# A change to a kernel

A Trainium2 kernel in raw Bass. Each change is traced through the code before it is run; then its result is given, and at the end why.

## The inputs

The reference program's inputs, by name, type and shape:

~~~text
x: float32 [2, 1024, 256]
ctx_1024: float32 [2, 77, 256]
mask_1x1xSxS2_ik0: int32 [1, 1, 1024, 77]
L0_xattn_Wq: float32 [256, 256]
L0_xattn_bq: float32 [256]
L0_xattn_Wk: float32 [256, 256]
L0_xattn_bk: float32 [256]
L0_xattn_Wv: float32 [256, 256]
L0_xattn_bv: float32 [256]
L0_xattn_Wo: float32 [256, 256]
L0_xattn_bo: float32 [256]
L0_ffn_norm_g: float32 [256]
L0_ffn_norm_b: float32 [256]
L0_ffn_slot_g: float32 [256]
L0_ffn_slot_b: float32 [256]
L0_ffn_scale: float32 [1]
L0_ffn_slot_embeds: float32 [16, 64, 256]
L0_ffn_Wg: float32 [16, 256, 512]
L0_ffn_bg: float32 [16, 512]
L0_ffn_Wu: float32 [16, 256, 512]
L0_ffn_bu: float32 [16, 512]
L0_ffn_Wd: float32 [16, 512, 256]
L0_ffn_bd: float32 [16, 256]
L1_xattn_Wq: float32 [256, 256]
L1_xattn_bq: float32 [256]
L1_xattn_Wkv: float32 [256, 512]
L1_xattn_bkv: float32 [512]
L1_xattn_Wproj: float32 [256, 256]
L1_xattn_bproj: float32 [256]
L1_ffn_P_w: float32 [64, 256]
L1_ffn_U1: float32 [12, 64]
L1_ffn_U2: float32 [12, 64]
L1_ffn_U3: float32 [12, 64]
L1_ffn_W1: float32 [12, 1024, 256]
L1_ffn_W2: float32 [12, 256, 1024]
L1_ffn_b2: float32 [12, 256]
~~~

## The kernel

This version passes the check below. Parts that the changes do not touch are left out, as marked.

~~~python
from contextlib import ExitStack, contextmanager
import concourse.bass as bass
from concourse import mybir
ALU = mybir.AluOpType
ACT = mybir.ActivationFunctionType
AX = mybir.AxisListType
F32 = mybir.dt.float32
BF16 = mybir.dt.bfloat16
I32 = mybir.dt.int32
U32 = mybir.dt.uint32
P = 128
B = 2
N = 1024
D = 256
# ... lines 15 to 24 left out
BANK = 512
# ... lines 26 to 36 left out
E0, SL, F0 = 16, 64, 512
NS = E0 * SL
CS = NS // P
KF = F0 // P
E1, HID = 12, 1024
TOP = 3
LT = (B * N * TOP + E1 * (P - 1)) // P
# ... lines 44 to 46 left out
HH = HID // 2
KQ = KH // 2
RING = 4
DIGIT = 32
AR = 4
GR = 3
QUAD = 4
EP = 32
EARLY = 7
# ... lines 56 to 59 left out
def wait(eng, sem, value):
    if isinstance(value, int) and value <= 0:
        return
    eng.wait_ge(sem, value)
def before(j, s, n, slots=2):
    return (j, s - n) if s >= n else (j - 1, s - n + slots)
def after(j, s, n, slots=2):
# ... lines 67 to 89 left out
def build(nc, t, out):
# ... lines 91 to 93 left out
    h_rows = [nc.dram_tensor(f"h_d{c}", (B * N, HH), F32, kind="Internal").ap() for c in range(2)]
    h_d = [a.rearrange("(i p) h -> i p h", p=P) for a in h_rows]
# ... lines 96 to 99 left out
    def sb(stack, name, shape, dt=F32):
        return stack.enter_context(nc.sbuf_tensor(name, shape, dt))
# ... lines 102 to 119 left out
    with ctx:
        X = sb(ctx, "X", [P, B, NT, D])
        ident = sb(ctx, "ident", [P, P])
        ones = sb(ctx, "ones", [1, P])
# ... lines 124 to 139 left out
        TT = B * NT
# ... lines 141 to 156 left out
        def slot_loads(act):
            act.dma_start(SE[:, :, :], t["m_se"].rearrange("(c p) d -> p c d", p=P)).then_inc(loaded_se, 16)
            for place, n in zip((sgains[:, 0], sgains[:, 1], gains[:, 0], gains[:, 1]), ("m_sg", "m_sb", "m_ng", "m_nb")):
                act.dma_start(place, t[n].partition_broadcast(P)).then_inc(loaded_gains, 16)
            act.dma_start(scl[:, :], t["m_scale"].partition_broadcast(P)).then_inc(loaded_gains, 16)
# ... lines 162 to 184 left out
        def norm_factors(a, n, twice=False):
            var = sem(a + "var")
            inv = sem(a + "inv")
            def begin(dve):
                me, ve, mo, vo = (stats[:, 0:n, i] for i in (1, 2, 4, 5))
                dve.memset(mhalf[:, 0:n], -0.5).then_inc(var, 1)
                dve.tensor_tensor(mean[:, 0:n], me, mo, ALU.add).then_inc(var, 1)
                dve.tensor_tensor(mdif[:, 0:n], me, mo, ALU.subtract).then_inc(var, 1)
                dve.tensor_tensor(veps[:, 0:n], ve, vo, ALU.add).then_inc(var, 1)
# ... lines 194 to 202 left out
                dve.tensor_scalar(veps[:, 0:n], vars_[:, 0:n], scale, offset, ALU.mult, ALU.add).then_inc(var, 1)
# ... lines 204 to 209 left out
        def slot_embeddings():
# ... lines 211 to 228 left out
            def affine(pool):
# ... lines 230 to 234 left out
                pool.tensor_tensor(SE[:, :, :], SE[:, :, :], sgains[:, 1:2, :].to_broadcast([P, CS, D]),
                                   ALU.add).then_inc(se_ready, 1)
# ... lines 237 to 242 left out
            def scalar(act, banks):
                act.wait_ge(se_mm, 1)
                for k in range(KD):
                    act.activation(seT[:, k, :], banks[:, k, :], ACT.Copy).then_inc(seT_ready, 1)
                act.wait_ge(seT_ready, KD)
            return vector, tensor, scalar, affine
        def attention(a, layer, masked, first=False, prefetch=None):
            _, Wk, Wv, Wq, Wo, bkc, bqc, bvr = att[layer]
            st = ExitStack()
            with st:
# ... lines 253 to 284 left out
                with nc.Block() as block:
                    @block.sync
                    def _(sp):
                        if first:
                            later_loads = input_loads(sp)
                        sp.dma_start(bob[:, :], t[a + "bo"].partition_broadcast(P)).then_inc(bob_ld, 16)
# ... lines 291 to 322 left out
                    def _(dve):
                        if first:
                            dve.memset(ones[:, :], 1.0).then_inc(ones_ready, 1)
# ... lines 326 to 333 left out
                        for m in range(KD):
                            dve.tensor_scalar(kT[:, m, :], psA[:, m, 0:B * S2], bkc[:, m:m + 1], SCALE,
                                              ALU.add, ALU.mult).then_inc(kv_sb, 1)
# ... lines 337 to 350 left out
                        if masked:
# ... lines 352 to 355 left out
                            dve.tensor_scalar(cap[:, :, :], cap[:, :, :], NEG, None, ALU.add).then_inc(cap_step, 1)
# ... lines 357 to 400 left out
                with nc.Block() as block:
# ... lines 402 to 411 left out
                    def _(dve):
# ... lines 413 to 455 left out
                        def residual(j, s, u):
                            dve.wait_ge(y_mm, u + 1)
                            dve.wait_ge(xb_ready, u + 1)
                            dve.tensor_tensor(X[:, s, j], psP[:, 1, 0:D], X[:, s, j], ALU.add).then_inc(y_done, 1)
# ... lines 460 to 482 left out
                    def _(pool):
                        pool.wait_ge(bob_ld, 16)
                        with pool.Fori(0, NT) as j:
                            for s in range(B):
                                pool.wait_ge(xn_ready, B * j + s + 1)
                                pool.tensor_tensor(X[:, s, j], X[:, s, j], bob[:, :], ALU.add).then_inc(xb_ready, 1)
                    @block.scalar
                    def _(act):
# ... lines 491 to 495 left out
                        def queries(j, s, u):
                            act.wait_ge(q_mm, u + 1)
                            wait(act, s_mm, NG * (u - 1))
                            for m in range(KD):
                                ins = act.activation(qT[:, s, m, :], psA[:, 1, m * P:(m + 1) * P], ACT.Identity,
                                                     bias=bqc[:, m:m + 1])
# ... lines 502 to 507 left out
                        def probs_T(j, s, u, g):
# ... lines 509 to 512 left out
                            act.activation(pT[:, s, full[0]:full[-1] + 1, :].rearrange("p c n -> p (c n)"),
                                           psP[:, g % 2 if g < 2 else 1, 0:len(full) * P], ACT.Copy).then_inc(pT_ready, 1)
                            for c in cs:
                                if CHR[c] < P:
                                    act.activation(pT[0:CHR[c], s, c, :],
                                                   psP[0:CHR[c], 1, (c - cs[0]) * P:(c - cs[0] + 1) * P],
                                                   ACT.Copy).then_inc(pT_ready, 1)
# ... lines 520 to 644 left out
        def soft_mixture():
            st = ExitStack()
            with st:
                L = sb(st, "m_L", [P, B, NT, NS])
                nmax = sb(st, "m_nmax", [P, B, NT])
                slT = sb(st, "m_slT", [P, KD, B, NS])
                wg = sb(st, "m_wg", [P, RING, KD, F0])
# ... lines 652 to 658 stand in the diff
                wg_ld = [sem(f"m_wg_ld{i}") for i in range(RING)]
                b_ld = sem("m_b_ld")
                begin, end, power = norm_factors("m_", TT, twice=True)
                def load_expert(sp, e, s):
# ... lines 663 to 669 stand in the diff
                    rest = slT[:, 1].rearrange("p b n -> p (b n)")
                    tn, xw = (rest[:, i * B * D:(i + 1) * B * D].rearrange("p (b d) -> p b d", b=B) for i in range(2))
# ... lines 672 to 674 left out
                    psT = ps(pre, "m_psT", [P, B, BANK])
# ... lines 676 to 692 left out
                    with nc.Block() as block:
                        @block.sync
                        def _(sp):
                            sp.dma_start(bgu[:, 0], t["m_bgT"]).then_inc(b_ld, 16)
                            sp.dma_start(bgu[:, 1], t["m_buT"]).then_inc(b_ld, 16)
                            for e in range(RING):
# ... lines 699 to 739 left out
                        def _(pool):
                            gain = Chain(pool, xl_step, B)
                            def affine(j, s, u):
# ... lines 743 to 746 left out
                                pool.tensor_tensor(xw[:, s], tn[:, s], gains[:, 1, :], ALU.add).then_inc(xl_ready, 1)
# ... lines 748 to 793 left out
                        def _(act):
                            def input_T(j, s, u):
# ... lines 796 to 799 left out
                                act.activation(XL[:, s, j, 0:D], xw[:, s, :], ACT.Copy).then_inc(xl_copy, 1)
                            def logits(j, s, u):
                                act.wait_ge(l_mm, u + 1)
                                act.activation(L[:, s, j, :], psL[:, s, :], ACT.Copy).then_inc(l_copy, 1)
# ... lines 804 to 811 left out
                            for b in range(B):
                                act.wait_ge(cb_mm, b + 1)
                                act.activation(cb[:, b, :], psL[:, 0, :], ACT.Copy).then_inc(cb_ready, 1)
                            act.wait_ge(cb_ready, B)
                mid = ExitStack()
                with mid:
# ... lines 818 to 827 left out
                    with nc.Block() as block:
# ... lines 829 to 853 left out
                        def _(act):
# ... lines 855 to 857 left out
                            for b in range(B):
# ... lines 859 to 868 left out
                                for k in range(KD):
                                    act.wait_ge(sl_mm, KD * b + k + 1)
                                    act.activation(slT[:, k, b, :].rearrange("p (h n) -> p h n", n=BANK),
                                                   acc[:, 2 * k:2 * k + 2, :], ACT.Copy).then_inc(slT_ready, 1)
# ... lines 873 to 899 left out
                with post:
# ... lines 901 to 905 left out
                    h_ready = sem("m_h_ready")
                    eo_mm = sem("m_eo_mm")
                    eo_ready = sem("m_eo_ready")
                    eo_moved = [sem(f"m_eo_moved{i}") for i in range(2)]
                    with exps:
                        TOK = B * SL
                        gt = sb(exps, "m_gt", [P, 2, KF, TOK])
                        up = sb(exps, "m_up", [P, 2, KF, TOK])
                        eo = sb(exps, "m_eo", [P, 2, D])
                        psG = ps(exps, "m_psG", [P, 2, 2, KF * TOK])
                        psE = ps(exps, "m_psE", [P, 2, BANK])
                        with nc.Block() as block:
                            def experts(eng, body):
                                for s in range(RING):
                                    body(s, 0, s)
                                with eng.Fori(1, E0 // RING - 1) as q:
                                    for s in range(RING):
                                        body(RING * q + s, q, s)
                                for s in range(RING):
                                    body(E0 - RING + s, E0 // RING - 1, s)
# ... lines 926 to 932 stand in the diff
                                        fetch(RING * q + s, q, s)
                            @block.tensor
                            def _(pe):
                                def gate_up(e, q, s):
                                    pe.wait_ge(wg_ld[s], 64 * q + 64)
                                    wait(pe, gu_read, 2 * (e - 1))
                                    for i, w in enumerate((wg, wu)):
                                        for f in range(KF):
                                            for k in range(KD):
                                                mm = pe.matmul(psG[:, s % 2, i, f * TOK:(f + 1) * TOK],
# ... lines 943 to 946 left out
                                def down(e, q, s):
# ... lines 948 to 957 stand in the diff
                                    down(e, q, s)
                                gate_up(0, 0, 0)
                                experts(pe, body)
                            @block.vector
                            def _(dve):
                                def biases(e, s):
                                    for i, dst in enumerate((gt, up)):
                                        dve.wait_ge(gu_mm, 2 * e + i + 1)
                                        wait(dve, eo_mm, e - 1)
                                        dve.tensor_tensor(
                                            dst[:, s % 2], psG[:, s % 2, i, :].rearrange("p (f n) -> p f n", f=KF),
                                            bgu[:, i, e, :].unsqueeze(2).to_broadcast([P, KF, TOK]), ALU.add
                                            ).then_inc(gu_read, 1)
                                def gated(e, s):
                                    dve.wait_ge(g_act, e + 1)
# ... lines 973 to 1000 stand in the diff
                                    for s in range(2):
                                        e = 2 * j + s
                                        pool.wait_ge(eo_ready, e + 1)
                                        for b in range(B):
                                            pool.dma_start(eos[s * SL:(s + 1) * SL, b, j, :],
                                                           eo[b * SL:(b + 1) * SL, s, :]).then_inc(eo_moved[s], 16)
                                for s in range(2):
                                    pool.wait_ge(eo_moved[s], 32 * (E0 // 2))
                    comb = ExitStack()
                    with comb:
# ... lines 1011 to 1015 left out
                        psY = ps(comb, "m_psY", [P, B, BANK])
# ... lines 1017 to 1023 left out
                        with nc.Block() as block:
                            @block.scalar
                            def _(act):
                                def exponent(j, s, u):
                                    wait(act, ec_mm, u - 1)
                                    wait(act, cy_step, u - 1)
                                    act.activation(ec[:, s, :], L[:, s, j, :], ACT.Exp, bias=nmax[:, s, bass.ds(j, 1)],
# ... lines 1031 to 1037 left out
                            def _(pe):
# ... lines 1039 to 1045 left out
                                def outputs(j, s, u):
                                    pe.wait_ge(ecT_ready, u + 1)
                                    wait(pe, cy_done, u - 1)
                                    for c in range(CS):
                                        mm = pe.matmul(psY[:, s, 0:D], ecT[:, s, c, :], eos[:, s, c, :],
                                                       start=c == 0, stop=c == CS - 1)
                                    mm.then_inc(cy_mm, 1)
# ... lines 1053 to 1059 left out
                            def _(dve):
# ... lines 1061 to 1065 left out
                                def residual(j, s, u):
# ... lines 1067 to 1071 left out
                                    dve.scalar_tensor_tensor(X[:, s, j], psY[:, s, 0:D], rdc[:, s:s + 1], X[:, s, j],
                                                             ALU.mult, ALU.add).then_inc(cy_done, 1)
# ... lines 1074 to 1087 left out
        def top3_mixture(W, W1, W2, w1_ld, w2_ld, load_w1_part):
            st = ExitStack()
            Xf = X[:, :, :, :].rearrange("p b t d -> p (b t) d")
            begin, end, power = norm_factors("f_", TT)
            with st:
# ... lines 1093 to 1096 left out
                late = [W[:, c * WH + EARLY * KD * HH:(c + 1) * WH] for c in range(2)]
                carved = [0]
                def carve(n):
                    carved[0] += n
                    assert carved[0] <= (E1 - EARLY) * KD * HH
                    return late[1][:, carved[0] - n:carved[0]]
# ... lines 1103 to 1111 stand in the diff
                allone = sb(st, "f_allone", [P, P])
                tokid = sb(st, "f_tokid", [P, 2, TT, TOP])
# ... lines 1114 to 1131 left out
                at_row = carve(AR * TOP * P // 2).bitcast(BF16).rearrange("p (a k n) -> p a k n", a=AR, k=TOP)
                at_eq = carve(AR * TOP * LT // 2).bitcast(BF16).rearrange("p (a k n) -> p a k n", a=AR, k=TOP)
                at_tile = carve(AR * TOP * LT).bitcast(BF16).rearrange("p (a k d n) -> p a k d n", a=AR, k=TOP, d=2)
                def over(v):
                    return v.unsqueeze(2).to_broadcast([P, TT, E1])
                def pick(dve, one, r, h):
                    for k in range(TOP):
# ... lines 1139 to 1141 left out
                        one.step(dve.scalar_tensor_tensor(eq, eq, -float(E1),
                                                          iota[:, 0:E1].unsqueeze(1).to_broadcast([P, TT, E1]),
                                                          ALU.mult, ALU.add))
# ... lines 1145 to 1248 left out
                with rt:
# ... lines 1250 to 1255 left out
                    psT = ps(rt, "f_psT", [P, 2, BANK])
# ... lines 1257 to 1277 left out
                    with nc.Block() as block:
                        @block.sync
                        def _(sp):
                            sp.dma_start(Pw[:, :, :], t["f_PwT"].rearrange("(k p) a -> p k a", p=P)).then_inc(ld, 16)
                            sp.dma_start(U[:, :], t["f_UT"]).then_inc(ld, 16)
                            sp.dma_start(iota[:, :], t["c_iota"].partition_broadcast(P)).then_inc(ld, 16)
# ... lines 1284 to 1331 left out
                        def _(act):
# ... lines 1333 to 1337 left out
                            def addresses(j, s, u):
                                act.wait_ge(a_mm, u + 1)
                                wait(act, z_mm, u - 1)
                                act.activation(aT[:, s % 2, :], psA[:, s % 2, 0:P], ACT.Copy).then_inc(a_ready, 1)
# ... lines 1342 to 1391 left out
                SUMS = 2 * TT
                def landed(n, slot, ring):
                    return 16 * len([i for i in range(n) if i % ring == slot])
                main = ExitStack()
                with main:
                    xTk = sb(main, "f_xTk", [P, LT, KD, P])
                    y_part = xTk[:, :, :, :].rearrange("p i k n -> p i (k n)")
                    ring = sb(main, "f_ring", [P, QUAD, HH])
                    po, hg = ring, ring
                    spent = att[1][0][:, :, :, :].rearrange("p w k d -> p (w k d)")
                    hs = spent[:, 0:2 * HH].rearrange("p (s h) -> p s h", s=2)
# ... lines 1403 to 1406 left out
                    last = W[:, 0:TT * TOP * D].rearrange("p (i k d) -> p i k d", k=TOP, d=D)
                    diag = y_part[:, 0:TT // 2 * TOP // 2, :].rearrange("p i (h n) -> p (i h) n", n=P)
# ... lines 1409 to 1420 stand in the diff
                    exp_ready = sem("f1_exp_ready")
                    chosen_ready = sem("f2_chosen_ready")
# ... lines 1423 to 1427 left out
                    list_ready = sem("f2_list_ready")
                    b2_clear = sem("f_b2_clear")
                    b2_ld = sem("f_b2_ld")
# ... lines 1431 to 1433 left out
                    b_mm = sem("f_b_mm")
                    b_done = sem("f_b_done")
# ... lines 1436 to 1438 left out
                    h_mm = sem("f1_h_mm")
                    po_ready = sem("f_po_ready")
                    po_stored = [sem(f"f_po_stored{i}") for i in range(QUAD)]
                    g_ld = [sem(f"f_g_ld{i}") for i in range(GR)]
                    s_step = sem("f_s_step")
                    hs_ready = sem("f_hs_ready")
                    hs_stored = [sem(f"f_hs_stored{i}") for i in range(2)]
# ... lines 1446 to 1453 left out
                    last_ld = [sem(f"f_last_ld{i}") for i in range(TT // 2)]
                    last_mm = sem("f_last_mm")
# ... lines 1456 to 1467 stand in the diff
                                wait(pool, xT_mm, i - QUAD + 1)
                                fetch(xg[:, i % QUAD, :], xn_d, toks[:, 0, i:i + 1], xg_ld[i % QUAD])
                            def all_products(c):
                                for s in range(QUAD):
# ... lines 1472 to 1483 stand in the diff
                            def hidden(m):
                                wait(pool, hT_mm, m - QUAD + 1)
# ... lines 1486 to 1492 stand in the diff
                            for i in range(LT):
                                tokens(i)
                            pool.wait_ge(list_ready, 1)
# ... lines 1496 to 1506 stand in the diff
                            for u in range(TT, SUMS):
                                for k in range(TOP):
                                    behind.append((u, k))
# ... lines 1510 to 1522 stand in the diff
                                if i >= QUAD:
# ... lines 1524 to 1527 left out
                        def _(pe):
                            def turn_tokens(i):
                                pe.wait_ge(xg_ld[i % QUAD], 16 * (i // QUAD + 1))
                                wait(pe, xT_ready, i - 1)
                                for k in range(KD):
                                    mm = pe.transpose(psT[:, i % 2, k * P:(k + 1) * P],
                                                      xg[:, i % QUAD, k * P:(k + 1) * P], ident[:, :])
                                mm.then_inc(xT_mm, 1)
                            def expand(n):
                                c, i = divmod(n, LT)
                                e = pe.value_load(owner[0:1, 0, i:i + 1], min_val=0, max_val=E1 - 1)
                                if c == 1:
                                    pe.wait_ge(w1_ld[1], e * 16 + 16)
# ... lines 1541 to 1545 left out
                                mm.then_inc(h_mm, 1)
                            def turn_weights():
                                pe.wait_ge(dwb_ready, 1)
                                for q in range(TT * EP // P):
                                    mm = pe.transpose(psD[:, q * P:(q + 1) * P],
                                                      dwb[:, q * P // EP:(q + 1) * P // EP, :].rearrange("p t e -> p (t e)"),
                                                      ident[:, :])
                                mm.then_inc(dwT_mm, 1)
                            def bias(i):
# ... lines 1555 to 1562 stand in the diff
                                wait(pe, hT_ready, m - 1)
                                for k in range(KQ):
# ... lines 1565 to 1567 left out
                            def contract(m):
                                c, i = divmod(m, LT)
                                e = pe.value_load(owner[0:1, 1, i:i + 1], min_val=0, max_val=E1 - 1)
                                pe.wait_ge(w2_ld[c], e * 16 + 16)
                                pe.wait_ge(hT_ready, m + 1)
                                if m >= 2:
                                    pe.wait_ge(ya_ready, min(m - 1, LT))
                                    wait(pe, yo_ready, m - 1 - LT)
                                for k in range(KQ):
                                    mm = pe.matmul(psY[:, m % 2, 0:D], hT[:, m % 2, k, :], W2[c][:, e, k, :],
                                                   start=k == 0, stop=k == KQ - 1)
                                mm.then_inc(y_mm, 1)
                            pe.wait_ge(w1_ld[0], 16 * E1)
                            turn_tokens(0)
                            for i in range(LT):
# ... lines 1583 to 1585 left out
                                if i == COUNT_AT:
                                    count(pe, psN, chosen_ready, count_mm)
                                if i == DWT_AT:
                                    turn_weights()
# ... lines 1590 to 1599 stand in the diff
                                    turn_hidden(m + 1)
                                contract(m)
                            pe.wait_ge(diag_ready, TT // 2 * TOP)
                            for i in range(1, TT, 2):
# ... lines 1604 to 1606 left out
                                for k in range(TOP):
                                    mm = pe.matmul(sum_banks[n % 4][:, 0:D], diag[:, n * TOP + k, :], last[:, i, k, :],
# ... lines 1609 to 1611 left out
                        def _(act):
                            def tokens_T(i):
                                act.wait_ge(xT_mm, i + 1)
                                act.activation(xTk[:, i].rearrange("p k n -> p (k n)"), psT[:, i % 2, 0:KD * P],
                                               ACT.Copy).then_inc(xT_ready, 1)
                            def products(n):
                                act.wait_ge(h_mm, n + 1)
                                wait(act, po_stored[n % QUAD], 16 * (n // QUAD))
                                act.activation(po[:, n % QUAD, :], psH[:, n % 2, :], ACT.Copy).then_inc(po_ready, 1)
# ... lines 1621 to 1625 left out
                            def first_part(i):
                                act.wait_ge(y_mm, i + 1)
                                act.activation(y_part[:, i, :], psY[:, i % 2, 0:D], ACT.Copy).then_inc(ya_ready, 1)
# ... lines 1629 to 1644 left out
                            for m in range(TILES):
# ... lines 1646 to 1650 left out
                                if 0 <= d < TT // 2 * TOP:
                                    i, k = 2 * (d // TOP) + 1, d % TOP
                                    act.wait_ge(yo_ready, DIAG_AT - 2)
                                    act.activation(diag[:, d, :], ident[:, :], ACT.Copy, scale=wt[:, 1, k, i:i + 1]
                                                   ).then_inc(diag_ready, 1)
                            for i in range(TT):
                                act.wait_ge(o_ready, i + 1)
                                act.dma_start(out_tiles[i], Xf[:, i, :]).then_inc(stored, 16)
                            act.wait_ge(stored, 16 * TT)
                        @block.vector
                        def _(dve):
# ... lines 1662 to 1675 left out
                            one.step(dve.tensor_tensor(den[:, :, :], wt[:, :, 0, :], wt[:, :, 1, :], ALU.add))
                            one.step(dve.tensor_tensor(den[:, :, :], den[:, :, :], wt[:, :, 2, :], ALU.add))
# ... lines 1678 to 1682 left out
                            for k in range(TOP):
                                one.step(dve.tensor_tensor(tmp[:, k], hot[:, 1, k], over(wt[:, 2, k, :]), ALU.mult),
                                         hold=False)
                            one.hold()
                            one.step(dve.tensor_tensor(tmp[:, 0], tmp[:, 0], tmp[:, 1], ALU.add))
                            one.step(dve.tensor_tensor(dwb[:, :, 0:E1], tmp[:, 0], tmp[:, 2], ALU.add))
# ... lines 1689 to 1703 stand in the diff
                            sums = Chain(dve, s_step, 2 * SUMS)
                            def combine(u):
                                i = u % TT
                                dve.wait_ge(g_ld[u % GR], 16 * TOP * (u // GR + 1))
                                wait(dve, hs_stored[u % 2], 16 * (u // 2))
                                h = hs[:, u % 2, :]
                                sums.step(dve.tensor_scalar(h, g[u // TT][:, u % GR, 0, :], wt[:, 0, 0, i:i + 1], None, ALU.mult))
                                sums.step(dve.scalar_tensor_tensor(h, g[u // TT][:, u % GR, 1, :], wt[:, 0, 1, i:i + 1], h,
                                                                   ALU.mult, ALU.add))
# ... lines 1713 to 1719 stand in the diff
                                m = LT + i
                                dve.wait_ge(y_mm, m + 1)
                                dve.wait_ge(ya_ready, i + 1)
                                wait(dve, yo_stored[i % QUAD], 16 * (i // QUAD))
                                dve.tensor_tensor(yo[:, i % QUAD, :], psY[:, m % 2, 0:D], y_part[:, i, :], ALU.add
                                                  ).then_inc(yo_ready, 1)
                            def weighted(i, k):
# ... lines 1727 to 1730 left out
                                dve.scalar_tensor_tensor(Xf[:, i, :], last[:, i, k, :], wt[:, 1, k, i:i + 1], Xf[:, i, :],
                                                         ALU.mult, ALU.add).then_inc(o_step if k < TOP - 1 else o_ready, 1)
                            def summed(i):
                                dve.wait_ge(last_mm, i // 2 + 1)
                                dve.tensor_tensor(Xf[:, i, :], sum_banks[i // 2 % 4][:, 0:D], Xf[:, i, :], ALU.add
                                                  ).then_inc(o_ready, 1)
                            for i in range(0, TT, 2):
                                weighted(i, 0)
                                if i >= 2:
                                    summed(i - 1)
                                for k in range(1, TOP):
                                    weighted(i, k)
                            summed(TT - 1)
                        @block.sync
                        def _(sp):
                            def store(n):
                                c, i = divmod(n, LT)
                                sp.wait_ge(po_ready, n + 1)
                                sp.dma_start(p1_d[c][i], po[:, n % QUAD, :]).then_inc(po_stored[n % QUAD], 16)
                            def load_w2(c, e):
                                wait(sp, w2_ld[c], 16 * e)
                                sp.dma_start(W2[c][:, e], t["f_W2T"][e][:, c * KQ:(c + 1) * KQ, :]).then_inc(w2_ld[c], 16)
# ... lines 1753 to 1776 stand in the diff
                            for i in range(TT):
                                s = i % (TT // 2)
# ... lines 1779 to 1787 left out
        w1_ld = [sem(f"f_w1_ld{c}") for c in range(2)]
        w2_ld = [sem(f"f_w2_ld{c}") for c in range(2)]
        def load_w1_part(sp, c, e):
            sp.dma_start(W1[c][:, e], t["f_W1T"][e][:, c * HH:(c + 1) * HH].rearrange("(k p) h -> p k h", p=P)
                         ).then_inc(w1_ld[c], 16)
        def load_w1(sp):
            for c in range(2):
                for e in range(E1 if c == 0 else EARLY):
                    load_w1_part(sp, c, e)
        with stage():
            attention("a1_", 1, False, prefetch=load_w1)
        with stage():
            top3_mixture(W, W1, W2, w1_ld, w2_ld, load_w1_part)
# ... lines 1801 to 1863 left out
~~~

## The check

Each version is built for the chip and then run in the instruction-level simulator with its race detector on. The run must end, and the outputs must be finite and agree with the reference within bounds. A version can fail by a data race, a semaphore race, a deadlock, NaN or inf, wrong values, a read of memory that it has not written, or a refusal by the build. The simulator fills memory that was never written with NaN and refuses most reads of bytes that still belong to an earlier tile.

## Change 1, to the kernel above

~~~diff
--- before.py
+++ after.py
@@ -652,7 +652,7 @@
                 wu = sb(st, "m_wu", [P, RING, KD, F0])
                 wd = sb(st, "m_wd", [P, RING, KF, D])
                 bgu = sb(st, "m_bgu", [P, 2, E0, KF])
-                bdr = sb(st, "m_bdr", [1, RING, D])
+                bdb = sb(st, "m_bdb", [P, RING, D])
                 tok = ExitStack()
                 XL = sb(tok, "m_XL", [P, B, NT, D + 1])
                 cb = sb(tok, "m_cb", [P, B, NS])
@@ -663,7 +663,7 @@
                     sp.dma_start(wg[:, s], t["m_Wg"][e].rearrange("(k p) f -> p k f", p=P)).then_inc(wg_ld[s], 16)
                     sp.dma_start(wu[:, s], t["m_Wu"][e].rearrange("(k p) f -> p k f", p=P)).then_inc(wg_ld[s], 16)
                     sp.dma_start(wd[:, s], t["m_Wd"][e].rearrange("(k p) d -> p k d", p=P)).then_inc(wg_ld[s], 16)
-                    sp.dma_start(bdr[:, s, :], t["m_bd"].rearrange("(a e) d -> a e d", a=1)[:, e, :]).then_inc(wg_ld[s], 16)
+                    sp.dma_start(bdb[:, s, :], t["m_bd"][e].partition_broadcast(P)).then_inc(wg_ld[s], 16)
                 pre = ExitStack()
                 with pre:
                     cm = slT[:, 0]
@@ -926,7 +926,7 @@
                             @block.sync
                             def _(sp):
                                 def fetch(e, q, s):
-                                    sp.wait_ge(eo_mm, e - RING + 1)
+                                    sp.wait_ge(eo_ready, e - RING + 1)
                                     load_expert(sp, e, s)
                                 with sp.Fori(1, E0 // RING) as q:
                                     for s in range(RING):
@@ -948,10 +948,9 @@
                                     pe.wait_ge(h_ready, e + 1)
                                     wait(pe, eo_ready, e - 1)
                                     for f in range(KF):
-                                        pe.matmul(psE[:, s % 2, 0:D], gt[:, s % 2, f, :], wd[:, s, f, :],
-                                                  start=f == 0, stop=False)
-                                    pe.matmul(psE[:, s % 2, 0:D], ones[0:1, 0:TOK], bdr[0:1, s, :], start=False, stop=True
-                                              ).then_inc(eo_mm, 1)
+                                        mm = pe.matmul(psE[:, s % 2, 0:D], gt[:, s % 2, f, :], wd[:, s, f, :],
+                                                       start=f == 0, stop=f == KF - 1)
+                                    mm.then_inc(eo_mm, 1)
                                 def body(e, q, s):
                                     if not (isinstance(e, int) and e == E0 - 1):
                                         gate_up(e + 1, *((q, s + 1) if s + 1 < RING else (q + 1, 0)))
@@ -973,28 +972,26 @@
                                     dve.wait_ge(gu_read, 2 * e + 2)
                                     dve.tensor_tensor(gt[:, s % 2], gt[:, s % 2], up[:, s % 2], ALU.mult
                                                       ).then_inc(h_ready, 1)
+                                def outputs(e, n, s):
+                                    dve.wait_ge(eo_mm, e + 1)
+                                    wait(dve, eo_moved[s % 2], 32 * n)
+                                    dve.tensor_tensor(eo[:, s % 2, :], psE[:, s % 2, 0:D], bdb[:, s, :], ALU.add
+                                                      ).then_inc(eo_ready, 1)
                                 def body(e, q, s):
                                     biases(e, s)
                                     gated(e, s)
+                                    if not (isinstance(e, int) and e == 0):
+                                        n = RING // 2 * q + s // 2
+                                        outputs(e - 1, n if s % 2 else n - 1, (s - 1) % RING)
                                 dve.wait_ge(b_ld, 32)
                                 experts(dve, body)
-                                dve.wait_ge(h_ready, E0)
+                                outputs(E0 - 1, E0 // 2 - 1, RING - 1)
                             @block.scalar
                             def _(act):
-                                def gelu(e, s):
+                                def gelu(e, q, s):
                                     act.wait_ge(gu_read, 2 * e + 1)
                                     act.activation(gt[:, s % 2], gt[:, s % 2], ACT.Gelu).then_inc(g_act, 1)
-                                def outputs(e, n, s):
-                                    act.wait_ge(eo_mm, e + 1)
-                                    wait(act, eo_moved[s % 2], 32 * n)
-                                    act.activation(eo[:, s % 2, :], psE[:, s % 2, 0:D], ACT.Copy).then_inc(eo_ready, 1)
-                                def body(e, q, s):
-                                    gelu(e, s)
-                                    if not (isinstance(e, int) and e == 0):
-                                        n = RING // 2 * q + s // 2
-                                        outputs(e - 1, n if s % 2 else n - 1, s - 1)
-                                experts(act, body)
-                                outputs(E0 - 1, E0 // 2 - 1, RING - 1)
+                                experts(act, gelu)
                             @block.gpsimd
                             def _(pool):
                                 with pool.Fori(0, E0 // 2) as j:
@@ -1103,9 +1100,7 @@
                 Z_flat = carve(R * TT * E1)
                 Z = Z_flat.rearrange("p (r t e) -> p r t e", r=R, t=TT)
                 dwb = Z_flat[:, 0:TT * EP].rearrange("p (t e) -> p t e", e=EP)
-                hot_flat = carve(2 * TOP * TT * E1)
-                hot = hot_flat.rearrange("p (h k t e) -> p h k t e", h=2, k=TOP, t=TT)
-                dwT = hot_flat[:, TOP * TT * E1:TOP * TT * E1 + TT * EP].rearrange("p (q n) -> p q n", n=P)
+                hot = carve(2 * TOP * TT * E1).rearrange("p (h k t e) -> p h k t e", h=2, k=TOP, t=TT)
                 tmp = carve(TOP * TT * E1).rearrange("p (k t e) -> p k t e", k=TOP, t=TT)
                 iota = sb(st, "f_iota", [P, P])
                 below = sb(st, "f_below", [P, P])
@@ -1409,12 +1404,12 @@
                     g = [a[:, 0:GR * TOP * HH].rearrange("p (s k h) -> p s k h", s=GR, k=TOP) for a in late]
                     den = sb(main, "f_den", [P, R, TT])
                     b2 = sb(main, "f_b2", [P, D])
+                    dwT = sb(main, "f_dwT", [P, TT * EP // P, P])
                     psT = ps(main, "f1_psT", [P, 2, BANK])
                     psH = ps(main, "f1_psH", [P, 2, HH])
                     psV = ps(main, "f1_psV", [P, 2, HH])
                     psY = ps(main, "f1_psY", [P, 2, BANK])
                     psN, psF, psD = psV[:, 0, :], psV[:, 1, :], psY[:, 0, :]
-                    psB = psY[:, :, 0:D]
                     sum_banks = [psT[:, 0, :], psT[:, 1, :], psH[:, 0, :], psH[:, 1, :]]
                     r1_step = sem("f1_r_step")
                     gap_ready = sem("f1_gap_ready")
@@ -1456,12 +1451,11 @@
                     o_step = sem("f_o_step")
                     o_ready = sem("f_o_ready")
                     stored = sem("f_stored")
-                    COUNT_AT, EXP_AT, DWT_AT, MATCH_AT, DIAG_AT = 6, 10, 24, 26, 20
+                    COUNT_AT, EXP_AT, DWT_AT, MATCH_AT, TAIL_AT, SPACE, DIAG_AT = 6, 10, 24, 26, 46, 3, 20
                     with nc.Block() as block:
                         @block.gpsimd
                         def _(pool):
                             def fetch(place, source, index, done):
-                                pool.nop(nofuse=True)
                                 pool.indirect_dma_start(place, None, source, bass.IndirectOffsetOnAxis(ap=index, axis=0)
                                                         ).then_inc(done, 16)
                             def tokens(i):
@@ -1472,12 +1466,9 @@
                                     pool.wait_ge(po_stored[s], landed((c + 1) * LT, s, QUAD))
                             def three(u, k):
                                 c, i = divmod(u, TT)
-                                wait(pool, hs_ready, u - GR + 1)
+                                if k == 0:
+                                    wait(pool, hs_ready, u - GR + 1)
                                 fetch(g[u // TT][:, u % GR, k, :], p1_rows[c], rows[:, k, i:i + 1], g_ld[u % GR])
-                            def store_sum(u):
-                                c, i = divmod(u, TT)
-                                pool.wait_ge(hs_ready, u + 1)
-                                pool.dma_start(h_d[c][i], hs[:, u % 2, :]).then_inc(hs_stored[u % 2], 16)
                             def all_sums(c):
                                 for s in range(2):
                                     pool.wait_ge(hs_stored[s], landed((c + 1) * TT, s, 2))
@@ -1486,7 +1477,6 @@
                                 fetch(hg[:, m % QUAD, :], h_rows[m // LT], toks[:, 1, m % LT:m % LT + 1], hg_ld[m % QUAD])
                             def scatter(i):
                                 pool.wait_ge(yo_ready, i + 1)
-                                pool.nop(nofuse=True)
                                 pool.indirect_dma_start(p2_rows, bass.IndirectOffsetOnAxis(ap=dest[:, i:i + 1], axis=0),
                                                         yo[:, i % QUAD, :], None).then_inc(yo_stored[i % QUAD], 16)
                             pool.memset(b2[:, :], 0.0).then_inc(b2_clear, 1)
@@ -1496,11 +1486,9 @@
                             all_products(0)
                             for u in range(TT):
                                 if u >= GR:
-                                    store_sum(u - GR)
+                                    pool.wait_ge(h_mm, LT + SPACE * u)
                                 for k in range(TOP):
                                     three(u, k)
-                            for u in range(TT - GR, TT):
-                                store_sum(u)
                             all_products(1)
                             all_sums(0)
                             behind = []
@@ -1510,13 +1498,9 @@
                             for m in range(LT):
                                 hidden(m)
                                 for u, k in behind[:1] if m >= QUAD - 1 else []:
-                                    if k == 0 and u - TT >= GR:
-                                        store_sum(u - GR)
                                     three(u, k)
                                     behind.pop(0)
                             assert not behind
-                            for u in range(SUMS - GR, SUMS):
-                                store_sum(u)
                             all_sums(1)
                             for i in range(LT):
                                 hidden(LT + i)
@@ -1555,8 +1539,8 @@
                                 q, r = divmod(i, P // EP)
                                 pe.wait_ge(dwT_ready, 1)
                                 pe.wait_ge(b2_ld, 16 * (P // EP))
-                                wait(pe, b_done, i - 1)
-                                pe.matmul(psB[:, i % 2, :], dwT[r * EP:(r + 1) * EP, q, :], b2[r * EP:(r + 1) * EP, :],
+                                wait(pe, b_done, i - 3)
+                                pe.matmul(sum_banks[i % 4][:, 0:D], dwT[r * EP:(r + 1) * EP, q, :], b2[r * EP:(r + 1) * EP, :],
                                           start=True, stop=True).then_inc(b_mm, 1)
                             def turn_hidden(m):
                                 pe.wait_ge(hg_ld[m % QUAD], 16 * (m // QUAD + 1))
@@ -1590,10 +1574,11 @@
                                 j = i - MATCH_AT
                                 if 0 <= j < TT:
                                     add_tokens(pe, j, j % AR, psF, row_ready, tile_ready, at_used, j == 0, j == TT - 1)
-                                    bias(j)
                             pe.wait_ge(w1_ld[1], 16 * EARLY)
                             for i in range(LT):
                                 expand(LT + i)
+                            for i in range(TT):
+                                bias(i)
                             turn_hidden(0)
                             for m in range(TILES):
                                 if m + 1 < TILES:
@@ -1689,15 +1674,11 @@
                             dve.sem_inc(dwb_ready, 1)
                             def bias(i):
                                 dve.wait_ge(b_mm, i + 1)
-                                dve.tensor_tensor(Xf[:, i, :], psB[:, i % 2, :], Xf[:, i, :], ALU.add).then_inc(b_done, 1)
+                                dve.tensor_tensor(Xf[:, i, :], sum_banks[i % 4][:, 0:D], Xf[:, i, :], ALU.add).then_inc(b_done, 1)
                             for i in range(TT):
                                 match_tile(dve, i, i % AR, at_used, at_step)
                                 match_row(dve, i, i % AR, at_used, row_ready)
                                 weigh_tile(dve, i, i % AR, at_step, tile_ready)
-                                if i >= 2:
-                                    bias(i - 2)
-                            for i in range(TT - 2, TT):
-                                bias(i)
                             dve.wait_ge(at_used, TT)
                             found_tokens(dve, one, 1, psF)
                             dve.sem_inc(list_ready, 1)
@@ -1713,7 +1694,11 @@
                                 dve.scalar_tensor_tensor(h, g[u // TT][:, u % GR, 2, :], wt[:, 0, 2, i:i + 1], h,
                                                          ALU.mult, ALU.add).then_inc(hs_ready, 1)
                             sums.turn(0)
-                            for u in range(SUMS):
+                            for u in range(TT):
+                                combine(u)
+                            for i in range(TT):
+                                bias(i)
+                            for u in range(TT, SUMS):
                                 combine(u)
                             sums.end()
                             for i in range(LT):
@@ -1753,24 +1738,34 @@
                             sp.wait_ge(b2_clear, 1)
                             for r in range(P // EP):
                                 sp.dma_start(b2[r * EP:r * EP + E1, :], t["f_b2"]).then_inc(b2_ld, 16)
+                            def store_sum(u):
+                                c, i = divmod(u, TT)
+                                sp.wait_ge(hs_ready, u + 1)
+                                sp.dma_start(h_d[c][i], hs[:, u % 2, :]).then_inc(hs_stored[u % 2], 16)
                             for i in range(LT):
                                 store(i)
-                            sp.wait_ge(list_ready, 1)
-                            for e in range(EARLY, E1):
-                                sp.wait_ge(w1_ld[1], 16 * e)
-                                load_w1_part(sp, 1, e)
-                                store(LT + e - EARLY)
-                            for i in range(E1 - EARLY, LT):
+                                e = EARLY + (i - TAIL_AT) // 2
+                                if i >= TAIL_AT and i % 2 == TAIL_AT % 2 and e < E1:
+                                    if e == EARLY:
+                                        sp.wait_ge(list_ready, 1)
+                                    sp.wait_ge(w1_ld[1], 16 * e)
+                                    load_w1_part(sp, 1, e)
+                            summed = 0
+                            for i in range(LT):
                                 store(LT + i)
-                                if i % 6 == 5 and i // 6 < EARLY:
-                                    load_w2(0, i // 6)
-                            sp.wait_ge(hs_ready, TT)
-                            for e in range(EARLY, E1):
-                                load_w2(0, e)
-                            for e in range(EARLY):
-                                load_w2(1, e)
-                            sp.wait_ge(hs_ready, SUMS)
-                            for e in range(EARLY, E1):
+                                if i >= SPACE * summed + 8 and summed < TT:
+                                    store_sum(summed)
+                                    summed += 1
+                                if i in (LT - 16, LT - 8):
+                                    load_w2(0, (i - LT + 16) // 8)
+                            assert summed == TT
+                            for u in range(TT):
+                                if u + 2 < E1:
+                                    load_w2(0, u + 2)
+                                elif u + 2 - E1 < 2:
+                                    load_w2(1, u + 2 - E1)
+                                store_sum(TT + u)
+                            for e in range(2, E1):
                                 load_w2(1, e)
                             for s in range(QUAD):
                                 sp.wait_ge(yo_stored[s], landed(LT, s, QUAD))
~~~

### Trace

1. The diff, hunk by hunk.
   - `bdr [1,RING,D]` becomes `bdb [P,RING,D]`, loaded by a partition broadcast of `m_bd[e]`.
   - The expert `fetch` waits on `eo_ready` instead of `eo_mm`.
   - `down` loses its ones-times-bias matmul. `eo_mm` moves to the last `f` matmul.
   - `outputs` moves from ACT to DVE and adds `bdb`. ACT runs only `gelu`.
   - `dwT` leaves the carved `hot` area and becomes a tensor in `main`. `psB` disappears.
   - Constants `TAIL_AT=46` and `SPACE=3` appear. The `nop`s before indirect DMAs go.
   - Pool `store_sum` moves to SP. Pool gathers wait on `h_mm`.
   - PE `bias` uses `sum_banks[i % 4]`, waits `b_done >= i-3`, and runs after all the expands.
   - DVE `bias` runs between the two halves of `combine`.
   - SP's order of stores, W1 tail loads, sums and W2 loads is rewritten.

2. Bias tile `bdb`. A `[1,4,256]` F32 tensor already reserves 4096 bytes on every partition, so `bdb` costs nothing more. Each slot receives four DMAs of 16, which matches `pe.wait_ge(wg_ld[s], 64 * q + 64)`. DVE has no direct wait on the load. Its `dve.wait_ge(eo_mm, e + 1)` follows PE's `down(e)`, and PE had waited for the load in `gate_up(e)`. That orders the read.

3. Is slot reuse safe? Fetching e=4 waits `eo_ready >= 1`, so `outputs(0)` has read `bdb[:,0]`. That output followed `down(0)`, which PE runs after `gate_up(0)`. At e=15 the wait is 12, so expert 11 in slot 3 is finished. All four buffers are covered.

4. Indices of `outputs` on DVE. At e=1 the call is `outputs(0, 0, 0)`. At e=4 (q=1, s=0), n=2 and the call is `outputs(3, 1, 3)`. At e=9 (q=2, s=1), n=4 and the call is `outputs(8, 4, 0)`. The tail is `outputs(15, 7, 3)`. Each n is floor(expert/2), and `bdb` uses the right ring slot.

5. Can this pipeline lock up? DVE body(e) needs `gate_up(e)`, then `down(e-1)`. PE runs `gate_up(e)` before `down(e-1)`, and that needs `h_ready >= e`, produced in DVE body(e-1). `down(e)` needs `eo_ready >= e-1`, produced in DVE body(e-1) as `outputs(e-2)`. There is no cycle. The removed final `h_ready` wait is implied by `eo_mm >= 16`.

6. `dwT`. TT is 16, so it holds 16*32 = 512 floats, 2 KiB per partition. The sum for `main` cannot be formed from printed lines. Leaving the carved area is needed, because the W1 tail load now lands there before `bias` reads `dwT`. The line that writes `dwT` is left out. The earlier version's `bias(0)` at i=26 waited on `dwT_ready` and `b2_ld`, so both signals come long before the last expands.

7. SP's first loop. LT = 7668 // 128 = 59. Tail loads fall at i=46, 48, 50, 52 and 54 for e=7..11. At 46 SP waits for `list_ready`, which needs `add_tokens` up to i = 26+15 = 41. Stores through 46 are already issued, so no ring slot needed by expand 41 is withheld.

8. SP's second loop. `store_sum(u)` comes at i = 3u+8, with u=15 at 53, which satisfies the assert. The gather for u >= 3 waits `h_mm >= 59+3u`. At u=15 that is 104, and SP has by then issued stores through index 112. `combine(u)` needs `store_sum(u-2)`, which is earlier in SP's order. No cycle appears.

9. Second half of the sums. `store_sum(16+u)` follows the load of expert u+2. If one entry of `behind` goes out per m from 3, its last gather is near m=3u+5, whose `hidden` needs `turn_hidden(3u+1)` and so `contract(3u-1)`. With about five tiles per expert, tile 3u-1 belongs to an expert well within those loaded. Only a very skewed routing could block.

10. PE `bias` in its new banks. `sum_banks` is `psT[:,0]`, `psT[:,1]`, `psH[:,0]`, `psH[:,1]`. `bias(0)` and `bias(1)` write `psT`, whose last readers are `tokens_T(58)` and `tokens_T(57)`. The expands consume `xTk`, so a wait on `xT_ready` is expected in their left-out lines. That part cannot be closed from print.

11. What about `psH`? ACT reads it in `products(n)`: `act.activation(po[:, n % QUAD, :], psH[:, n % 2, :], ACT.Copy).then_inc(po_ready, 1)`. The last expand is n=117, whose result lies in `psH[:,1]`. PE then issues `bias(0)` to `bias(3)`, and `bias(3)` writes `sum_banks[3]`, which is that same `psH[:,1]`, with `start=True`.

12. Which waits stand between `expand(117)` and `bias(3)`? The body of `bias` is fully printed: `dwT_ready >= 1`, `b2_ld >= 64`, and `wait(pe, b_done, i - 3)`. At i=3 the last value is 0, and `wait` returns without emitting anything. The first two were met long before. `bias(0)` to `bias(2)` also have non-positive `b_done` values.

13. Could the left-out lines of `expand` close it? They sit before `expand(117)`'s own matmuls. `products(117)` waits `h_mm >= 118`, which only that expand's completion gives, so no wait inside it can cover that read. It also waits `po_stored[1]` for 16*29, a DMA completion, which can delay it further. PE order says nothing about ACT's read.

14. Consequence. PE may overwrite `psH[:,1]` columns 0..255 while or before ACT copies the hidden products there. The Trainium skill's PSUM page says a TensorE write and a ScalarE read on one bank and quadrant at once raise a collision, and that engines need a semaphore by bank. `bias(2)` against `products(116)` in `psH[:,0]` is probably open too, depending on the hidden expand wait.

15. Remaining places. From `bias(4)` on, `b_done >= i-3` covers the DVE read of the same bank. W2 loads for e>=7 of half 0 follow `hs_ready >= 16`, and those of half 1 follow `hs_ready >= 32`, so the gather buffers are released. The removed `nop`s carried no semaphore. `three` waits only at k=0, which covers k=1 and 2 on the same queue.

16. Weighing. Space growth of 2 KiB and skewed routing are weak possibilities. The unordered pair `bias(3)` and `products(117)` exists on every schedule, since no printed or possible left-out wait joins them. The forecast is that the race detector reports a conflict in the `psH` banks.

Verdict before the run: it fails with a data race (chance of passing: 5 in 100).

### Result

The version failed with a data race.

~~~text
PsumBankConflict: PSUM bank conflict (core 0): Activation READ(f1_psH) and the earlier PE WRITE(f1_psH) both use PSUM bank 2, partitions 0-31, and nothing orders them: the earlier instruction is PE instruction #2677 and engine Activation is only synchronized with PE instructions through #2672.
Prior Instruction I-10433 :  PE Matmult wait:S[f_b2_ld]>=64 out=[dt.float32@f1_psH_set:[[1024, 128], [1, 256]]] in=[dt.float32@f_b2_set+16384:[[256, 32], [1, 256]], dt.float32@f_dwT_set+32768:[[512, 32], [1, 128]]] start_tensor_calc=True stop_tensor_calc=True tile_size=(32, 128) tile_position=(64, 0)  update:S[f_b_mm]++1
Current Instruction I-17063 : ACT Activation wait:S[f_po_stored0]>=464 out=[dt.float32@f_ring_set:[[2048, 128], [1, 512]]] in=[dt.float32@f1_psH_set:[[1024, 128], [1, 512]], 0, 1, 0] func=ActivationFunctionType.Copy  update:S[f_po_ready]++1
~~~

## Trying a fix

Step 14 names this pair, beside step 11's: the write at tile_position (64, 0) is `bias(2)`, and the read waiting for `f_po_stored0` >= 464 = 16 * 29 is `products(116)`. PE must wait for `po_ready` 2 * LT = 118, which covers both `psH` banks.

~~~diff
--- before.py
+++ after.py
@@ -1578,4 +1578,5 @@
                             for i in range(LT):
                                 expand(LT + i)
+                            pe.wait_ge(po_ready, 2 * LT)
                             for i in range(TT):
                                 bias(i)
~~~

The wait stands before every `bias`, so ACT has read both `psH` banks, and its earlier `psT` reads precede those in its order. `products(117)` needs `store(113)`, which SP reaches after `store_sum(15)`; DVE runs `combine(15)` before its first `bias`, so no cycle appears. What remains is a fault hidden later: the second half of the sums against the W2 loads, or an order in left-out lines. That risk is moderate. Chance of passing: 84 in 100.

The patched version passed the check.

The pass confirms that the new wait orders ACT's `psH` reads before the bias writes in the simulator; the patched version was not run on a chip. It cures the fault with more order than needed. "PE must wait for `po_ready` 2 * LT" is too strong: 117 before `bias(2)` and 118 before `bias(3)` would do. `bias(0)` and `bias(1)` write `psT`, which `products` never reads, so they need no wait on it. That ACT's `psT` reads are over by then rests on lines left out: ACT's order of `tokens_T` and `products`, and the waits of `expand`.

## Why change 1 failed

The deciding rule is that, with no barrier between, a PSUM bank and quadrant may be written again by PE only after a semaphore shows that ACT's last read of it is over. The Trainium skill's PSUM page asks for such a wait per bank and quadrant. Before the change, bias results went to `psB`, on `psY`, which `products` never reads. A chip could lose product data or raise a collision (not run).

The trace in hindsight. The forecast of the trace was right. Steps 11 to 13 decided it: `bias` enters the `psH` banks with no wait on ACT. They argued from `bias(3)` and `products(117)`; the message names the sibling pair that step 14 called "probably open" and settles that doubt. No run names the pair of step 13, but the printed waits leave it open, and the patched version's wait orders both.

Step 8 is false in "has by then issued stores through index 112": at `h_mm` 104, `store(112)` still waits for `po_ready` 113. The absence of a cycle stands, since `expand` goes on without that gather.

Step 9's tiles per expert was a guess. Its "`store_sum(16+u)` follows the load of expert u+2" holds only for u up to 9: at u=10 and 11 SP loads experts 0 and 1 of half 1, and from u=12 on it loads nothing there. Step 10 rested on left-out lines.

To carry over. When a result moves to PSUM banks that another stage has just used, find the last reader of each bank and the wait that orders it before the first new write. A ring wait such as `i - 3` emits nothing on the first trips and counts only the new stage's own reads.
